# A change to a kernel

A Trainium2 kernel in raw Bass. Each change is traced through the code before it is run; then its result is given, and at the end why.

## The inputs

From the reference program:

~~~python
kernel_name = 'mk_prb_d1_jaxref_r4_5be171'
~~~

The reference program's inputs, by name, type and shape:

~~~text
L0_attn_x: float32 [8, 512, 256]
L0_attn_WQ: float32 [256, 256]
L0_attn_WK: float32 [256, 256]
L0_attn_WV: float32 [256, 256]
L0_attn_WO: float32 [256, 256]
L0_ffn_Wq: float32 [16, 256, 64]
L0_ffn_Wk: float32 [16, 256, 64]
L0_ffn_Wv: float32 [16, 8, 256, 64]
L0_ffn_Wo: float32 [16, 8, 64, 256]
L0_ffn_Wsel_v: float32 [16, 8, 256]
L0_ffn_Wsel_o: float32 [16, 8, 256]
L0_ffn_ln1_g: float32 [256]
L0_ffn_ln1_b: float32 [256]
L0_ffn_ln2_g: float32 [256]
L0_ffn_ln2_b: float32 [256]
L0_ffn_W1: float32 [256, 1024]
L0_ffn_b1: float32 [1024]
L0_ffn_W2: float32 [1024, 256]
L0_ffn_b2: float32 [256]
~~~

## The kernel

This version passes the check below. Parts that the changes do not touch are left out, as marked.

~~~python
from contextlib import ExitStack
import concourse.bass as bass
from concourse import mybir
B, S, D = 8, 512, 256
H = 16
CA = D // H
P, E = 64, 8
F = 1024
NROT = 32
HALF = NROT // 2
EPS = 1e-5
NP = 128
TT = S // NP
KC = D // NP
FC = F // NP
HP = H // 2
NQK = 4 * P
NA = 6 * CA
NPROJ = NQK + NA
EP = E // 2
G2 = 2 * E
STK = 6 * CA
BIG = 1e30
SIG_ONE = 17.4
JOBS = ([("proj", t) for t in range(TT)] + [("gt", "last"), ("pvb", "last"), ("pva", "last")]
# ... lines 26 to 29 left out
NJ = len(JOBS)
LATE = [j for j in JOBS if "last" in j]
EARLY = [j for j in JOBS if "last" not in j]
FIRST, INNER, TAIL = range(3)
UNITS = 16
FILL = {0: [("v", 0, 0)], 1: [("v", 0, 1)], 2: [("v", 0, 2)], 3: [("v", 0, 3)],
# ... lines 36 to 39 left out
X_T, X_GATE, X_S1T, X_F1, X_F2, X_WO, NX = 0, 2, 6, 8, 16, 20, 24
XB = 4
PRIME = 6
def unit(u):
    return u // 8, (u % 8) // 2, u % 2 == 1
def place(kind, job):
    if kind == FIRST:
        return EARLY.index(job)
    if kind == TAIL:
        return HP * NJ - len(LATE) + LATE.index(job)
    return JOBS.index(job) - len(LATE)
def o_place(kind, which, e):
    if kind == FIRST:
        return e
    if kind == TAIL:
        return (HP * 2 - 1) * EP + e
    return e - EP if which == "last" else e
def fill(kind, u):
    return [f for f in FILL[u] if kind == INNER or "last" not in f]
def build(nc, x, wqk, wv, wo, wsel, w_out, w1, w2, b1, rows, ident, ident_h, mask, sel, rope, rank, a_scratch, out):
    f32, bf16 = mybir.dt.float32, mybir.dt.bfloat16
    ALU, ACT, AX = mybir.AluOpType, mybir.ActivationFunctionType, mybir.AxisListType
    x_v = x.rearrange("b (t p) d -> b p t d", p=NP)
    out_v = out.rearrange("b (t p) d -> b p t d", p=NP)
    with ExitStack() as ctx:
        def sb(name, shape, dt=f32):
            return ctx.enter_context(nc.sbuf_tensor(name, shape, dt))
        def sem(name):
            return ctx.enter_context(nc.semaphore(name))
        first_dve = sb("first_dve", [1, 8])
        first_act = sb("first_act", [1, 16])
        ident_sb = sb("ident_sb", [NP, NP])
        ident_hb = sb("ident_hb", [NP, NP], bf16)
        mask_sb = sb("mask_sb", [NP, NP], bf16)
# ... lines 74 to 82 left out
        zero_hb = sb("zero_hb", [NP, S], bf16)
        wqk_sb = sb("wqk_sb", [NP, KC, NPROJ])
        wv_sb = sb("wv_sb", [NP, KC, 2 * E * P])
        wo_sb = sb("wo_sb", [NP, 2 * EP, D])
        x_sb = sb("x_sb", [NP, TT, D])
        xn = sb("xn", [NP, TT, D])
        xnT = sb("xnT", [NP, KC, S])
        stats = sb("stats", [NP, TT, 6])
        mv = sb("mv", [NP, TT, 2])
        var = sb("var", [NP, TT])
        root = sb("root", [NP, TT])
        rstd = sb("rstd", [NP, TT])
        logit = sb("logit", [NP, TT, 2 * H * E])
        sig = sb("sig", [NP, TT, 2 * H * E])
        gate = sb("gate", [NP, TT, 2 * H * E])
        pick = sb("pick", [NP, TT, 2 * H * E])
        best = sb("best", [NP, TT, 2 * H])
        s1 = sb("s1", [NP, TT, D])
        s1T = sb("s1T", [NP, KC, S])
        hT = sb("hT", [NP, FC, S])
        aT = sb("aT", [NP, KC, S])
        acc = sb("acc", [NP, TT, D])
        fin = sb("fin", [NP, TT, D])
        raw = sb("raw", [NP, TT, NPROJ])
        rot = sb("rot", [NP, 4, TT, 4, HALF])
        qT = sb("qT", [NP, S])
        kz = sb("kz", [NP, 2, S])
        part = sb("part", [NP, 4, TT, 3, CA], bf16)
        rest = sb("rest", [NP, 2, 4, TT, CA])
        stack = sb("stack", [NP, 4, TT, 6, CA], bf16)
# ... lines 113 to 115 left out
        v_sb = sb("v_sb", [NP, TT, 2, P])
        peak = sb("peak", [NP, UNITS])
        bias = sb("bias", [NP, UNITS])
        den = sb("den", [NP, 2, 2, TT])
        rden = sb("rden", [NP, 2, 2, TT])
        probs = sb("probs", [NP, 2, S])
        ptb = sb("ptb", [NP, TT, S])
        pta = sb("pta", [NP, TT, S])
        gs = sb("gs", [NP, 2, 3, TT, E])
        gpart = sb("gpart", [NP, 2, TT, 3, E], bf16)
        gT = sb("gT", [NP, S], bf16)
        oT = sb("oT", [NP, S])
# ... lines 128 to 130 left out
        bank = [ctx.enter_context(nc.psum_tensor(f"bank{i}", [NP, S], f32)) for i in range(8)]
        ybank = [bank[0], bank[1]]
        sbank = [bank[2], bank[3]]
        tbank = [bank[4], bank[5]]
# ... lines 135 to 139 left out
        wv_in = [sem("wv_in0"), sem("wv_in1")]
        wo_in = [sem("wo_in0"), sem("wo_in1")]
        a_stored = [sem("a_stored0"), sem("a_stored1")]
        a_in = sem("a_in")
        out_stored = sem("out_stored")
        zeroed = sem("zeroed")
        x_full = sem("x_full")
        x_free = [sem(f"x_free{i}") for i in range(XB)]
# ... lines 148 to 154 left out
        w_full = sem("w_full")
        w_free = [sem("w_free0"), sem("w_free1")]
# ... lines 157 to 159 left out
        v_ready = sem("v_ready")
        s_full = sem("s_full")
        bias_ready = sem("bias_ready")
        exp_done = sem("exp_done")
        a_scaled = sem("a_scaled")
        t_full = sem("t_full")
        t_free = sem("t_free")
        gpart_ready = sem("gpart_ready")
        o_done = sem("o_done")
        dve_step = sem("dve_step")
        batch_step = sem("batch_step")
        pool_step = sem("pool_step")
        block = ctx.enter_context(nc.Block())
        @block.sync
        def _(sp):
            for dst, src in ((ident_sb[:], ident), (ident_hb[:], ident_h), (mask_sb[:], mask), (sel_sb[:], sel),
                             (rope_sb[:], rope), (rank_sb[:], rank), (b1_sb[:], b1), (rows_sb[:], rows),
                             (wsel_sb[:], wsel), (w_out_sb[:], w_out), (w1_sb[:], w1), (w2_sb[:], w2)):
                sp.dma_start(dst, src).then_inc(consts_in, 16)
            with sp.Fori(0, B) as b:
                sp.wait_ge(batch_done, b + PRIME)
                sp.wait_ge(out_stored, b * 16 + PRIME)
                sp.dma_start(x_sb[:], x_v[bass.ds(b, 1), :, :, :].rearrange("b p t d -> p (b t) d")).then_inc(x_in, 16)
                with sp.Fori(0, HP) as p:
                    it = b * HP + p
                    sp.wait_ge(rope_ready, it + PRIME)
                    sp.dma_start(wqk_sb[:], wqk[bass.ds(p, 1), :, :, :].rearrange("o q k n -> (o q) k n")).then_inc(wqk_in, 16)
                    for j in range(2):
                        sp.wait_ge(v_ready, it * (2 * TT) + (j - 1) * TT + PRIME)
                        sp.dma_start(wv_sb[:, :, j * E * P:(j + 1) * E * P], wv[bass.ds(p, 1), :, :, j * E * P:(j + 1) * E * P].rearrange("o q k n -> (o q) k n")).then_inc(wv_in[j], 16)
                    for j in range(2):
                        sp.wait_ge(o_done, it * (2 * EP) + (j - 1) * EP + PRIME)
                        sp.dma_start(wo_sb[:, j * EP:(j + 1) * EP, :], wo[bass.ds(p, 1), :, j * EP:(j + 1) * EP, :].rearrange("o q k n -> (o q) k n")).then_inc(wo_in[j], 16)
                for j in range(2):
                    sp.wait_ge(a_stored[j], b * (HP * 16) + HP * 16 + PRIME)
                sp.dma_start(aT[:], a_scratch.rearrange("(k q) t -> q k t", q=NP)).then_inc(a_in, 16)
                sp.wait_ge(batch_done, b + 1 + PRIME)
                sp.dma_start(out_v[bass.ds(b, 1), :, :, :].rearrange("b p t d -> p (b t) d"), fin[:]).then_inc(out_stored, 16)
            sp.wait_ge(out_stored, B * 16 + PRIME)
        @block.gpsimd
        def _(pool):
            nc.gpsimd.memset(zero_hb[:], 0.0).then_inc(zeroed, 1)
            nc.gpsimd.memset(kz[:], 0.0).then_inc(zeroed, 1)
            nc.gpsimd.memset(gT[:], 0.0).then_inc(zeroed, 1)
            with pool.Fori(0, B) as b:
                def w_read(kind, b, p, job):
                    at = place(kind, job)
                    pool.wait_ge(w_free[at % 2], b * (HP * NJ // 2) + p * (NJ // 2) + at // 2 + 1 + PRIME)
                def pair(b, p, kind):
                    it = b * HP + p
                    n = 0
                    STEPS = 4
                    def made(ins):
                        nonlocal n
                        n += 1
                        ins.then_inc(pool_step, 1)
                        pool.wait_ge(pool_step, it * STEPS + n)
                    for t in (TT - 2, TT - 1):
                        w_read(kind, b, p, ("proj", t))
                    src = raw[:, :, NQK:NQK + 4 * CA].rearrange("q t (g c) -> q g t c", g=4)
                    zeros = zero_hb[:, 0:4 * TT * CA].rearrange("q (g t c) -> q g t c", g=4, t=TT)
                    made(nc.gpsimd.tensor_tensor(part[:, :, :, 0, :], src, zeros, ALU.add))
                    made(nc.gpsimd.tensor_tensor(rest[:, 0], src, part[:, :, :, 0, :], ALU.subtract))
                    made(nc.gpsimd.tensor_tensor(part[:, :, :, 1, :], rest[:, 0], zeros, ALU.add))
                    made(nc.gpsimd.tensor_tensor(part[:, :, :, 2, :], rest[:, 0], part[:, :, :, 1, :], ALU.subtract))
                    pq = part[:, 0:2].rearrange("q g t s c -> q (g t) s c")
                    pk = part[:, 2:4].rearrange("q g t s c -> q (g t) s c")
                    sq = stack[:, 0:2].rearrange("q g t s c -> q (g t) s c")
                    sk = stack[:, 2:4].rearrange("q g t s c -> q (g t) s c")
                    nc.gpsimd.tensor_tensor(sq[:, :, 0:3, :], pq[:, :, 0:1, :].to_broadcast([NP, 2 * TT, 3, CA]),
                                            zero_hb[:, 0:6 * TT * CA].rearrange("q (g s c) -> q g s c", s=3, c=CA), ALU.add).then_inc(stack_ready, 1)
                    nc.gpsimd.tensor_copy(sq[:, :, 3:5, :], pq[:, :, 1:2, :].to_broadcast([NP, 2 * TT, 2, CA])).then_inc(stack_ready, 1)
                    nc.gpsimd.tensor_copy(sq[:, :, 5, :], pq[:, :, 2, :]).then_inc(stack_ready, 1)
                    nc.gpsimd.tensor_copy(sk[:, :, 0:3, :], pk).then_inc(stack_ready, 1)
                    nc.gpsimd.tensor_copy(sk[:, :, 3:5, :], pk[:, :, 0:2, :]).then_inc(stack_ready, 1)
                    nc.gpsimd.tensor_copy(sk[:, :, 5, :], pk[:, :, 0, :]).then_inc(stack_ready, 1)
                    if kind == INNER:
                        w_read(kind, b, p, ("pva", "last"))
                    nc.gpsimd.tensor_tensor(va[:], raw[:, :, NQK + 4 * CA:], zero_hb[:, 0:TT * 2 * CA].rearrange("q (t c) -> q t c", t=TT), ALU.add).then_inc(va_ready, 1)
                pair(b, 0, FIRST)
                with pool.Fori(1, HP) as p:
                    pair(b, p, INNER)
        @block.tensor
        def _(pe):
            pe.wait_ge(consts_in, 12 * 16)
            pe.wait_ge(zeroed, 3)
            for i, s in enumerate((w_full, o_done, t_full)):
                nc.tensor.matmul(bank[7][:, 16 * i:16 * i + 16], zero_hb[:, 0:NP], zero_hb[:, 0:16], start=True, stop=True).then_inc(s, PRIME)
            with pe.Fori(0, B) as b:
                def x_bank(n):
                    pe.wait_ge(x_free[n % XB], b * (NX // XB) + n // XB + PRIME)
                    return xbank[n % XB]
                def x_read(n):
                    pe.wait_ge(x_free[n % XB], b * (NX // XB) + n // XB + 1 + PRIME)
                pe.wait_ge(xn_ready, b + 1)
                for k in range(KC):
                    o = x_bank(X_T + k)
# ... lines 257 to 271 left out
                def pair(b, p, kind):
                    it = b * HP + p
                    last_it = it - 1 if kind == INNER else b * HP + (HP - 1)
                    def w_bank(job):
                        at = place(kind, job)
                        pe.wait_ge(w_free[at % 2], b * (HP * NJ // 2) + p * (NJ // 2) + at // 2 + PRIME)
                        return wbank[at % 2]
                    def w_read(job):
                        at = place(kind, job)
                        pe.wait_ge(w_free[at % 2], b * (HP * NJ // 2) + p * (NJ // 2) + at // 2 + 1 + PRIME)
                    def v_job(j, t):
                        o = w_bank(("v", j, t))
                        if t == 0:
                            pe.wait_ge(wv_in[j], it * 16 + 16)
                        for k in range(KC):
                            mm = nc.tensor.matmul(o[:], xnT[:, k, t * NP:(t + 1) * NP], wv_sb[:, k, j * E * P:(j + 1) * E * P], start=k == 0, stop=k == KC - 1)
                        mm.then_inc(w_full, 1)
                    def scores(u):
                        j, qt, causal = unit(u)
                        pe.wait_ge(exp_done, it * UNITS + u - 1 + PRIME)
                        o = sbank[u % 2]
                        qs = slice(qt * NP, (qt + 1) * NP)
                        if causal:
                            nc.tensor.matmul(o[:, 0:(qt + 1) * NP], stackT[:, j, qs], stackT[:, 2 + j, 0:(qt + 1) * NP], start=True, stop=False)
                            mm = nc.tensor.matmul(o[:, qs], ident_hb[:], mask_sb[:], start=False, stop=True)
                        else:
                            mm = nc.tensor.matmul(o[:], qT[:, qs], kz[:, j, :], start=True, stop=True)
                        mm.then_inc(s_full, 1)
                    def turn(u):
                        j, qt, causal = unit(u)
                        pe.wait_ge(t_free, it * UNITS + u - 1 + PRIME)
                        if causal:
                            pe.wait_ge(a_scaled, it * 8 + u // 2 + 1)
                        else:
                            pe.wait_ge(exp_done, it * UNITS + u + 1 + PRIME)
                        for c in range(qt + 1 if causal else TT):
                            mm = nc.tensor.transpose(tbank[u % 2][:, c * NP:(c + 1) * NP], probs[:, u % 2, c * NP:(c + 1) * NP], ident_sb[:])
                        mm.then_inc(t_full, 1)
                    def attend(which):
                        j, of = (0, it) if which == "this" else (1, last_it)
                        o = w_bank(("gt", which))
                        pe.wait_ge(gpart_ready, of * 2 + j + 1)
                        for t in range(TT):
                            mm = nc.tensor.transpose(o.bitcast(bf16)[0:3 * E, t * NP:(t + 1) * NP], gpart[:, j, t].rearrange("q s e -> q (s e)"), ident_hb[:])
                        mm.then_inc(w_full, 1)
                        o = w_bank(("pvb", which))
                        pe.wait_ge(v_ready, of * (2 * TT) + TT * j + TT + PRIME)
                        pe.wait_ge(t_free, of * UNITS + 8 * j + 8 + PRIME)
                        for k in range(TT):
                            mm = nc.tensor.matmul(o[0:P, :], v_sb[:, k, j, :], ptb[:, k, :], start=k == 0, stop=k == TT - 1)
                        mm.then_inc(w_full, 1)
                        o = w_bank(("pva", which))
                        pe.wait_ge(va_ready, of + 1)
                        for k in range(TT):
                            mm = nc.tensor.matmul(o[0:CA, k * NP:S], va[:, k, j * CA:(j + 1) * CA], pta[:, k, k * NP:S], start=k == 0, stop=k == TT - 1)
                        mm.then_inc(w_full, 1)
                    def spread(which, e):
                        if e == 0:
                            w_read(("gt", which))
                        o = w_bank(("g", which, e))
                        nc.tensor.matmul(o[:], sel_sb[:, e, :], gT[:], start=True, stop=True).then_inc(w_full, 1)
                    def project(which, e):
                        j, of = (0, it) if which == "this" else (1, last_it)
                        w_read(("g", which, e))
                        if e == 0:
                            pe.wait_ge(wo_in[j], of * 16 + 16)
                        for t in range(TT):
                            mm = nc.tensor.matmul(ybank[t // 2][:, (t % 2) * D:(t % 2 + 1) * D], u_sb[:, e % 2, t * NP:(t + 1) * NP], wo_sb[:, j * EP + e, :], start=False, stop=False, skip_group_check=True)
                        mm.then_inc(o_done, 1)
# ... lines 341 to 392 left out
                    pair(b, p, INNER)
                pair(b, 0, TAIL)
                pe.wait_ge(exp_done, b * (HP * UNITS) + HP * UNITS + PRIME)
                pe.wait_ge(t_free, b * (HP * UNITS) + HP * UNITS + PRIME)
                pe.wait_ge(s1_ready, b + 1)
                for k in range(KC):
                    o = x_bank(X_S1T + k)
# ... lines 400 to 411 left out
                for t in range(TT):
# ... lines 413 to 415 left out
                    mm.then_inc(x_full, 1)
                pe.wait_ge(a_in, b * 16 + 16)
                for t in range(TT):
                    o = x_bank(X_WO + t)
# ... lines 420 to 422 left out
        @block.scalar
        def _(act):
            act.wait_ge(consts_in, 12 * 16)
            for i, s in enumerate((exp_done, t_free, *x_free, *w_free, *a_stored)):
                nc.scalar.activation(first_act[:, i:i + 1], ident_sb[0:1, 0:1], ACT.Copy).then_inc(s, PRIME)
            with act.Fori(0, B) as b:
                def roots(i):
                    act.wait_ge(var_ready, b * 3 + i + 1)
                    nc.scalar.activation(root[:], var[:], ACT.Sqrt).then_inc(root_ready, 1)
                roots(0)
                for k in range(KC):
                    act.wait_ge(x_full, b * NX + X_T + k + 1)
                    nc.scalar.activation(xnT[:, k, :], xbank[(X_T + k) % XB][:], ACT.Copy).then_inc(x_free[(X_T + k) % XB], 1)
                for t in range(TT):
                    act.wait_ge(x_full, b * NX + X_GATE + t + 1)
                    nc.scalar.activation(logit[:, t, :], xbank[(X_GATE + t) % XB][:, 0:2 * H * E], ACT.Copy).then_inc(x_free[(X_GATE + t) % XB], 1)
                for n in range(X_GATE, X_S1T):
                    act.wait_ge(x_free[n % XB], b * (NX // XB) + n // XB + 1 + PRIME)
                nc.scalar.activation(sig[:], logit[:], ACT.Sigmoid).then_inc(sig_ready, 1)
                def pair(b, p, kind):
                    it = b * HP + p
                    last_it = it - 1 if kind == INNER else b * HP + (HP - 1)
                    def drain(job, *copies):
                        at = place(kind, job)
                        act.wait_ge(w_full, b * (HP * NJ) + p * NJ + at + 1 + PRIME)
                        for dst, src in copies:
                            last = nc.scalar.activation(dst, src(wbank[at % 2]), ACT.Copy)
                        last.then_inc(w_free[at % 2], 1)
                    def exps(u):
                        j, qt, causal = unit(u)
                        w = (qt + 1) * NP if causal else S
                        act.wait_ge(bias_ready, it * UNITS + u + 1)
                        act.wait_ge(t_full, it * UNITS + u - 1 + PRIME)
                        nc.scalar.activation(probs[:, u % 2, 0:w], sbank[u % 2][:, 0:w], ACT.Exp, bias=bias[:, u:u + 1],
                                             scale=CA ** -0.5 if causal else P ** -0.5,
                                             accum_out=den[:, j, int(causal), qt:qt + 1]).then_inc(exp_done, 1)
                    def turned(u):
                        j, qt, causal = unit(u)
                        act.wait_ge(t_full, it * UNITS + u + 1 + PRIME)
                        n = qt + 1 if causal else TT
                        dst = pta if causal else ptb
                        nc.scalar.activation(dst[:, 0:n, qt * NP:(qt + 1) * NP], tbank[u % 2][:, 0:n * NP].rearrange("q (c m) -> q c m", m=NP),
                                             ACT.Copy).then_inc(t_free, 1)
                    def attend(which):
                        j = 0 if which == "this" else 1
                        drain(("gt", which), (gT[0:3 * E, :], lambda o: o.bitcast(bf16)[0:3 * E, 0:S]))
                        drain(("pvb", which), (oT[0:P, :], lambda o: o[0:P, :]), (oT[P:NP, :], lambda o: o[0:P, :]))
                        of = it if which == "this" else last_it
                        act.wait_ge(a_stored[j], of * 16 + PRIME)
                        drain(("pva", which), (a_st[:, j, :], lambda o: o[0:CA, :]))
                        at = place(kind, ("pva", which))
                        act.wait_ge(w_free[at % 2], b * (HP * NJ // 2) + p * (NJ // 2) + at // 2 + 1 + PRIME)
                        row = p * (2 * CA) if which == "this" else (HP * 2 - 1) * CA if kind == TAIL else p * (2 * CA) - CA
                        rows = a_scratch[row:row + CA, :] if isinstance(row, int) else a_scratch[bass.ds(row, CA), :]
                        act.dma_start(rows, a_st[:, j, :]).then_inc(a_stored[j], 16)
                    if kind == TAIL:
                        attend("last")
                        return
                    for t in range(TT):
                        drain(("proj", t), (raw[:, t, :], lambda o: o[:, 0:NPROJ]))
                    if kind == INNER:
                        attend("last")
                    drain(("qt", 0), (qT[:], lambda o: o[:]))
                    drain(("kt", 0), (kz[0:P, 0, :], lambda o: o[0:P, :]), (kz[P:NP, 1, :], lambda o: o[P:NP, :]))
                    for i, name in enumerate(("sq", "sk")):
                        drain((name, 0), (stackT[:, 2 * i:2 * i + 2, :], lambda o: o.bitcast(bf16)[0:STK, :].rearrange("q (g s) -> q g s", g=2)))
                    exps(0)
                    for u in range(UNITS):
                        if u + 1 < UNITS:
                            exps(u + 1)
                        if u == 8:
                            attend("this")
                        turned(u)
# ... lines 496 to 509 left out
        def _(dve):
            BSTEPS, PSTEPS = 41, 36
# ... lines 512 to 515 left out
            with dve.Fori(0, B) as b:
                nb = 0
                def made(ins):
                    nonlocal nb
                    nb += 1
                    ins.then_inc(batch_step, 1)
                    dve.wait_ge(batch_step, b * BSTEPS + nb)
# ... lines 523 to 540 left out
                def row(i):
                    return rows_sb[:, i:i + 1, :].to_broadcast([NP, TT, D])
# ... lines 543 to 566 left out
                def pair(b, p, kind):
                    it = b * HP + p
                    n_p = 0
                    def step(ins):
                        nonlocal n_p
                        n_p += 1
                        ins.then_inc(dve_step, 1)
                        dve.wait_ge(dve_step, it * PSTEPS + n_p)
                    def w_filled(job):
                        at = place(kind, job)
                        dve.wait_ge(w_full, b * (HP * NJ) + p * NJ + at + 1 + PRIME)
                        return wbank[at % 2], w_free[at % 2]
                    def w_read(job):
                        at = place(kind, job)
                        dve.wait_ge(w_free[at % 2], b * (HP * NJ // 2) + p * (NJ // 2) + at // 2 + 1 + PRIME)
                    def v_gate(j, t):
                        o, free = w_filled(("v", j, t))
                        g = gates[:, t, 0, j * E:(j + 1) * E].unsqueeze(2).to_broadcast([NP, E, P])
                        nc.vector.tensor_tensor(vm[:, t % 2, :].rearrange("q (e c) -> q e c", e=E), o[:].rearrange("q (e c) -> q e c", e=E), g, ALU.mult).then_inc(free, 1)
                        w_read(("v", j, t))
                        nc.vector.tensor_reduce(v_sb[:, t, j, :], vm[:, t % 2, :].rearrange("q (e c) -> q c e", e=E), AX.X, ALU.add).then_inc(v_ready, 1)
                    def row_peak(u):
                        j, qt, causal = unit(u)
                        dve.wait_ge(s_full, it * UNITS + u + 1)
                        step(nc.vector.tensor_reduce(peak[:, u:u + 1], sbank[u % 2][:, 0:(qt + 1) * NP if causal else S], AX.X, ALU.max))
                        nc.vector.tensor_scalar(bias[:, u:u + 1], peak[:, u:u + 1], -(CA ** -0.5 if causal else P ** -0.5), None, ALU.mult).then_inc(bias_ready, 1)
                    def scale_probs(u):
                        j, qt, causal = unit(u)
                        w = (qt + 1) * NP
                        dve.wait_ge(exp_done, it * UNITS + u + 1 + PRIME)
                        step(nc.vector.reciprocal(rden[:, j, 1, qt:qt + 1], den[:, j, 1, qt:qt + 1]))
                        nc.vector.tensor_scalar(probs[:, u % 2, 0:w], probs[:, u % 2, 0:w], rden[:, j, 1, qt:qt + 1], None, ALU.mult).then_inc(a_scaled, 1)
                    def gate_parts(j):
                        dve.wait_ge(exp_done, it * UNITS + 8 * j + 7 + PRIME)
                        step(nc.vector.reciprocal(rden[:, j, 0, :], den[:, j, 0, :]))
                        step(nc.vector.tensor_tensor(gs[:, j, 0], gates[:, :, 1, j * E:(j + 1) * E], rden[:, j, 0, :].unsqueeze(2).to_broadcast([NP, TT, E]), ALU.mult))
                        step(nc.vector.tensor_copy(gpart[:, j, :, 0, :], gs[:, j, 0]))
                        step(nc.vector.tensor_tensor(gs[:, j, 1], gs[:, j, 0], gpart[:, j, :, 0, :], ALU.subtract))
                        step(nc.vector.tensor_copy(gpart[:, j, :, 1, :], gs[:, j, 1]))
                        nc.vector.tensor_tensor(gpart[:, j, :, 2, :], gs[:, j, 1], gpart[:, j, :, 1, :], ALU.subtract).then_inc(gpart_ready, 1)
                    def u_gate(which, e):
                        if e == 0:
                            w_read(("pvb", which))
                        o, free = w_filled(("g", which, e))
                        dve.wait_ge(o_done, b * (HP * 2 * EP) + p * (2 * EP) + o_place(kind, which, e) - 1 + PRIME)
                        nc.vector.tensor_tensor(u_sb[:, e % 2, :], o[:], oT[:], ALU.mult).then_inc(free, 1)
                    if kind == TAIL:
                        for e in range(EP):
                            u_gate("last", e)
                        return
                    step(nc.vector.tensor_copy(gates[:], gate[:].rearrange("q t (v n) -> q t v n", v=2)[:, :, :, bass.ds(p * G2, G2)]))
# ... lines 618 to 627 left out
                    nc.vector.tensor_tensor(a, rot[:, 0], rot[:, 1], ALU.subtract)
                    nc.vector.tensor_tensor(c, rot[:, 2], rot[:, 3], ALU.add).then_inc(rope_ready, 1)
                    if kind == INNER:
                        u_gate("last", 0)
                        u_gate("last", 1)
                    row_peak(0)
                    for u in range(UNITS):
                        if u + 1 < UNITS:
                            row_peak(u + 1)
                        if unit(u)[2]:
                            scale_probs(u)
                        for what, which, *e in fill(kind, u):
                            if what == "v":
                                v_gate(which, *e)
                            elif what == "g":
                                u_gate(which, *e)
                        if u % 8 == 7:
                            gate_parts(u // 8)
                    assert n_p == PSTEPS, n_p
                pair(b, 0, FIRST)
                with dve.Fori(1, HP) as p:
                    pair(b, p, INNER)
                pair(b, 0, TAIL)
                dve.wait_ge(o_done, b * (HP * 2 * EP) + HP * 2 * EP + PRIME)
                for i, y in enumerate(ybank):
                    nc.vector.tensor_tensor(s1[:, 2 * i:2 * i + 2, :], y[:].rearrange("q (t d) -> q t d", t=2), xn[:, 2 * i:2 * i + 2, :], ALU.add).then_inc(y_free, 1)
                dve.wait_ge(y_free, b * 2 + 2 + PRIME)
                made(normalize(s1, s1, 1))
                made(nc.vector.tensor_tensor(s1[:], s1[:], row(0), ALU.mult))
                nc.vector.tensor_tensor(s1[:], s1[:], row(1), ALU.add).then_inc(s1_ready, 1)
                dve.wait_ge(s1_ready, b + 1)
                for t in range(TT):
# ... lines 660 to 672 left out
def kernel(**inputs):
# ... lines 674 to 679 left out
    def chunks(w):
        return np.ascontiguousarray(w.reshape(-1, NP, w.shape[1]).transpose(1, 0, 2))
    f = "L0_ffn_"
    cols = []
# ... lines 684 to 711 left out
    args = [nc.dram_tensor("in_" + k, v.shape, mb.dt.from_np(v.dtype), kind="ExternalInput").ap() for k, v in arrays.items()]
    scratch = nc.dram_tensor("a_scratch", (D, S), mb.dt.float32, kind="Internal").ap()
    out = nc.dram_tensor("out", (B, S, D), mb.dt.float32, kind="ExternalOutput").ap()
# ... lines 715 to 718 left out
~~~

## The check

Each version is built for the chip and then run in the instruction-level simulator with its race detector on. The run must end, and the outputs must be finite and agree with the reference within bounds. A version can fail by a data race, a semaphore race, a deadlock, NaN or inf, wrong values, a read of memory that it has not written, or a refusal by the build. The simulator fills memory that was never written with NaN and refuses most reads of bytes that still belong to an earlier tile.

## Change 1, to the kernel above

~~~diff
--- before.py
+++ after.py
@@ -58,6 +58,7 @@
     return [f for f in FILL[u] if kind == INNER or "last" not in f]
 def build(nc, x, wqk, wv, wo, wsel, w_out, w1, w2, b1, rows, ident, ident_h, mask, sel, rope, rank, a_scratch, out):
     f32, bf16 = mybir.dt.float32, mybir.dt.bfloat16
+    f32r = mybir.dt.float32r
     ALU, ACT, AX = mybir.AluOpType, mybir.ActivationFunctionType, mybir.AxisListType
     x_v = x.rearrange("b (t p) d -> b p t d", p=NP)
     out_v = out.rearrange("b (t p) d -> b p t d", p=NP)
@@ -67,6 +68,8 @@
         def sem(name):
             return ctx.enter_context(nc.semaphore(name))
         first_dve = sb("first_dve", [1, 8])
+        first_pool = sb("first_pool", [1, 8])
+        primer = sb("primer", [1, 8])
         first_act = sb("first_act", [1, 16])
         ident_sb = sb("ident_sb", [NP, NP])
         ident_hb = sb("ident_hb", [NP, NP], bf16)
@@ -83,10 +86,14 @@
         zero_hb = sb("zero_hb", [NP, S], bf16)
         wqk_sb = sb("wqk_sb", [NP, KC, NPROJ])
         wv_sb = sb("wv_sb", [NP, KC, 2 * E * P])
+        wv_h = sb("wv_h", [NP, KC, 2 * E * P], f32r)
+        wv_l = sb("wv_l", [NP, KC, 2 * E * P], f32r)
         wo_sb = sb("wo_sb", [NP, 2 * EP, D])
         x_sb = sb("x_sb", [NP, TT, D])
         xn = sb("xn", [NP, TT, D])
         xnT = sb("xnT", [NP, KC, S])
+        xnT_h = sb("xnT_h", [NP, KC, S], f32r)
+        xnT_l = sb("xnT_l", [NP, KC, S], f32r)
         stats = sb("stats", [NP, TT, 6])
         mv = sb("mv", [NP, TT, 2])
         var = sb("var", [NP, TT])
@@ -97,16 +104,17 @@
         gate = sb("gate", [NP, TT, 2 * H * E])
         pick = sb("pick", [NP, TT, 2 * H * E])
         best = sb("best", [NP, TT, 2 * H])
-        s1 = sb("s1", [NP, TT, D])
-        s1T = sb("s1T", [NP, KC, S])
+        s1 = logit
+        s1T = sig[:].rearrange("q t n -> q (t n)").rearrange("q (k s) -> q k s", k=KC)
+        aT = pick[:].rearrange("q t n -> q (t n)").rearrange("q (k s) -> q k s", k=KC)
         hT = sb("hT", [NP, FC, S])
-        aT = sb("aT", [NP, KC, S])
         acc = sb("acc", [NP, TT, D])
         fin = sb("fin", [NP, TT, D])
         raw = sb("raw", [NP, TT, NPROJ])
         rot = sb("rot", [NP, 4, TT, 4, HALF])
-        qT = sb("qT", [NP, S])
-        kz = sb("kz", [NP, 2, S])
+        q_s = sb("q_s", [NP, 2, S], f32r)
+        k_h = sb("k_h", [NP, 2, S], f32r)
+        k_l = sb("k_l", [NP, 2, S], f32r)
         part = sb("part", [NP, 4, TT, 3, CA], bf16)
         rest = sb("rest", [NP, 2, 4, TT, CA])
         stack = sb("stack", [NP, 4, TT, 6, CA], bf16)
@@ -119,8 +127,11 @@
         den = sb("den", [NP, 2, 2, TT])
         rden = sb("rden", [NP, 2, 2, TT])
         probs = sb("probs", [NP, 2, S])
-        ptb = sb("ptb", [NP, TT, S])
-        pta = sb("pta", [NP, TT, S])
+        v_hl = sb("v_hl", [NP, TT, 2, 2 * P], f32r)
+        ptb_h = sb("ptb_h", [NP, TT, S], f32r)
+        ptb_l = sb("ptb_l", [NP, TT, S], f32r)
+        o_low = sb("o_low", [P, S])
+        pta = hT[:, 0:TT, :]
         gs = sb("gs", [NP, 2, 3, TT, E])
         gpart = sb("gpart", [NP, 2, TT, 3, E], bf16)
         gT = sb("gT", [NP, S], bf16)
@@ -163,7 +174,13 @@
         exp_done = sem("exp_done")
         a_scaled = sem("a_scaled")
         t_full = sem("t_full")
-        t_free = sem("t_free")
+        t_free = [sem("t_free_expert"), sem("t_free_causal")]
+        t_high = sem("t_high")
+        half_out = sem("half_out")
+        wv_split = [sem("wv_split0"), sem("wv_split1")]
+        xnT_high = sem("xnT_high")
+        xnT_split = sem("xnT_split")
+        v_split = sem("v_split")
         gpart_ready = sem("gpart_ready")
         o_done = sem("o_done")
         dve_step = sem("dve_step")
@@ -185,21 +202,23 @@
                     sp.wait_ge(rope_ready, it + PRIME)
                     sp.dma_start(wqk_sb[:], wqk[bass.ds(p, 1), :, :, :].rearrange("o q k n -> (o q) k n")).then_inc(wqk_in, 16)
                     for j in range(2):
-                        sp.wait_ge(v_ready, it * (2 * TT) + (j - 1) * TT + PRIME)
+                        sp.wait_ge(wv_split[j], it + PRIME)
                         sp.dma_start(wv_sb[:, :, j * E * P:(j + 1) * E * P], wv[bass.ds(p, 1), :, :, j * E * P:(j + 1) * E * P].rearrange("o q k n -> (o q) k n")).then_inc(wv_in[j], 16)
                     for j in range(2):
                         sp.wait_ge(o_done, it * (2 * EP) + (j - 1) * EP + PRIME)
                         sp.dma_start(wo_sb[:, j * EP:(j + 1) * EP, :], wo[bass.ds(p, 1), :, j * EP:(j + 1) * EP, :].rearrange("o q k n -> (o q) k n")).then_inc(wo_in[j], 16)
                 for j in range(2):
                     sp.wait_ge(a_stored[j], b * (HP * 16) + HP * 16 + PRIME)
-                sp.dma_start(aT[:], a_scratch.rearrange("(k q) t -> q k t", q=NP)).then_inc(a_in, 16)
+                sp.dma_start(aT, a_scratch.rearrange("(k q) t -> q k t", q=NP)).then_inc(a_in, 16)
                 sp.wait_ge(batch_done, b + 1 + PRIME)
                 sp.dma_start(out_v[bass.ds(b, 1), :, :, :].rearrange("b p t d -> p (b t) d"), fin[:]).then_inc(out_stored, 16)
             sp.wait_ge(out_stored, B * 16 + PRIME)
         @block.gpsimd
         def _(pool):
             nc.gpsimd.memset(zero_hb[:], 0.0).then_inc(zeroed, 1)
-            nc.gpsimd.memset(kz[:], 0.0).then_inc(zeroed, 1)
+            nc.gpsimd.memset(first_pool[:], 0.0).then_inc(zeroed, 1)
+            for i, s in enumerate(wv_split):
+                nc.gpsimd.memset(primer[:, i:i + 1], 0.0).then_inc(s, PRIME)
             nc.gpsimd.memset(gT[:], 0.0).then_inc(zeroed, 1)
             with pool.Fori(0, B) as b:
                 def w_read(kind, b, p, job):
@@ -208,12 +227,23 @@
                 def pair(b, p, kind):
                     it = b * HP + p
                     n = 0
-                    STEPS = 4
+                    STEPS = 8
                     def made(ins):
                         nonlocal n
                         n += 1
                         ins.then_inc(pool_step, 1)
                         pool.wait_ge(pool_step, it * STEPS + n)
+                    def split_wv(j):
+                        cols = slice(j * E * P, (j + 1) * E * P)
+                        pool.wait_ge(wv_in[j], it * 16 + 16)
+                        pool.wait_ge(v_ready, it * (2 * TT) + (j - 1) * TT + PRIME)
+                        made(nc.gpsimd.tensor_tensor(wv_h[:, :, cols], wv_sb[:, :, cols], zero_hb[:, None, :].to_broadcast([NP, KC, E * P]), ALU.add))
+                        nc.gpsimd.tensor_tensor(wv_l[:, :, cols], wv_sb[:, :, cols], wv_h.bitcast(f32)[:, :, cols], ALU.subtract).then_inc(wv_split[j], 1)
+                    def split_v(j):
+                        pool.wait_ge(v_ready, it * (2 * TT) + TT * j + TT + PRIME)
+                        made(nc.gpsimd.tensor_tensor(v_hl[:, :, j, 0:P], v_sb[:, :, j, :], zero_hb[:, 0:TT * P].rearrange("q (t c) -> q t c", t=TT), ALU.add))
+                        nc.gpsimd.tensor_tensor(v_hl[:, :, j, P:2 * P], v_sb[:, :, j, :], v_hl.bitcast(f32)[:, :, j, 0:P], ALU.subtract).then_inc(v_split, 1)
+                    split_wv(0)
                     for t in (TT - 2, TT - 1):
                         w_read(kind, b, p, ("proj", t))
                     src = raw[:, :, NQK:NQK + 4 * CA].rearrange("q t (g c) -> q g t c", g=4)
@@ -235,7 +265,16 @@
                     nc.gpsimd.tensor_copy(sk[:, :, 5, :], pk[:, :, 0, :]).then_inc(stack_ready, 1)
                     if kind == INNER:
                         w_read(kind, b, p, ("pva", "last"))
+                    split_wv(1)
                     nc.gpsimd.tensor_tensor(va[:], raw[:, :, NQK + 4 * CA:], zero_hb[:, 0:TT * 2 * CA].rearrange("q (t c) -> q t c", t=TT), ALU.add).then_inc(va_ready, 1)
+                    split_v(0)
+                    split_v(1)
+                    assert n == STEPS, n
+                for k in range(KC):
+                    pool.wait_ge(x_free[(X_T + k) % XB], b * (NX // XB) + 1 + PRIME)
+                    nc.gpsimd.tensor_tensor(xnT_h[:, k, :], xnT[:, k, :], zero_hb[:], ALU.add).then_inc(xnT_high, 1)
+                    pool.wait_ge(xnT_high, b * KC + k + 1)
+                    nc.gpsimd.tensor_tensor(xnT_l[:, k, :], xnT[:, k, :], xnT_h.bitcast(f32)[:, k, :], ALU.subtract).then_inc(xnT_split, 1)
                 pair(b, 0, FIRST)
                 with pool.Fori(1, HP) as p:
                     pair(b, p, INNER)
@@ -245,6 +284,13 @@
             pe.wait_ge(zeroed, 3)
             for i, s in enumerate((w_full, o_done, t_full)):
                 nc.tensor.matmul(bank[7][:, 16 * i:16 * i + 16], zero_hb[:, 0:NP], zero_hb[:, 0:16], start=True, stop=True).then_inc(s, PRIME)
+            def three(out, chunks):
+                n = 0
+                for lh, ll, rh, rl in chunks:
+                    for lhs, rhs in ((lh, rh), (lh, rl), (ll, rh)):
+                        n += 1
+                        last = nc.tensor.matmul(out, lhs, rhs, start=n == 1, stop=n == 3 * len(chunks))
+                return last
             with pe.Fori(0, B) as b:
                 def x_bank(n):
                     pe.wait_ge(x_free[n % XB], b * (NX // XB) + n // XB + PRIME)
@@ -282,10 +328,10 @@
                     def v_job(j, t):
                         o = w_bank(("v", j, t))
                         if t == 0:
-                            pe.wait_ge(wv_in[j], it * 16 + 16)
-                        for k in range(KC):
-                            mm = nc.tensor.matmul(o[:], xnT[:, k, t * NP:(t + 1) * NP], wv_sb[:, k, j * E * P:(j + 1) * E * P], start=k == 0, stop=k == KC - 1)
-                        mm.then_inc(w_full, 1)
+                            pe.wait_ge(wv_split[j], it + 1 + PRIME)
+                            pe.wait_ge(xnT_split, b * KC + KC)
+                        three(o[:], [(xnT_h[:, k, t * NP:(t + 1) * NP], xnT_l[:, k, t * NP:(t + 1) * NP],
+                                      wv_h[:, k, j * E * P:(j + 1) * E * P], wv_l[:, k, j * E * P:(j + 1) * E * P]) for k in range(KC)]).then_inc(w_full, 1)
                     def scores(u):
                         j, qt, causal = unit(u)
                         pe.wait_ge(exp_done, it * UNITS + u - 1 + PRIME)
@@ -295,11 +341,12 @@
                             nc.tensor.matmul(o[:, 0:(qt + 1) * NP], stackT[:, j, qs], stackT[:, 2 + j, 0:(qt + 1) * NP], start=True, stop=False)
                             mm = nc.tensor.matmul(o[:, qs], ident_hb[:], mask_sb[:], start=False, stop=True)
                         else:
-                            mm = nc.tensor.matmul(o[:], qT[:, qs], kz[:, j, :], start=True, stop=True)
+                            nc.tensor.matmul(o[:], q_s[:, j, qs], k_h[:, j, :], start=True, stop=False)
+                            mm = nc.tensor.matmul(o[:], q_s[:, j, qs], k_l[:, j, :], start=False, stop=True)
                         mm.then_inc(s_full, 1)
                     def turn(u):
                         j, qt, causal = unit(u)
-                        pe.wait_ge(t_free, it * UNITS + u - 1 + PRIME)
+                        pe.wait_ge(t_free[u % 2], it * (UNITS // 2) + u // 2 + PRIME)
                         if causal:
                             pe.wait_ge(a_scaled, it * 8 + u // 2 + 1)
                         else:
@@ -315,13 +362,15 @@
                             mm = nc.tensor.transpose(o.bitcast(bf16)[0:3 * E, t * NP:(t + 1) * NP], gpart[:, j, t].rearrange("q s e -> q (s e)"), ident_hb[:])
                         mm.then_inc(w_full, 1)
                         o = w_bank(("pvb", which))
-                        pe.wait_ge(v_ready, of * (2 * TT) + TT * j + TT + PRIME)
-                        pe.wait_ge(t_free, of * UNITS + 8 * j + 8 + PRIME)
+                        pe.wait_ge(v_split, of * 2 + j + 1)
+                        pe.wait_ge(t_free[0], of * (UNITS // 2) + 4 * j + 4 + PRIME)
                         for k in range(TT):
-                            mm = nc.tensor.matmul(o[0:P, :], v_sb[:, k, j, :], ptb[:, k, :], start=k == 0, stop=k == TT - 1)
+                            nc.tensor.matmul(o[:], v_hl[:, k, j, :], ptb_h[:, k, :], start=k == 0, stop=False)
+                            mm = nc.tensor.matmul(o[:], v_hl[:, k, j, :], ptb_l[:, k, :], start=False, stop=k == TT - 1)
                         mm.then_inc(w_full, 1)
                         o = w_bank(("pva", which))
                         pe.wait_ge(va_ready, of + 1)
+                        pe.wait_ge(t_free[1], of * (UNITS // 2) + 4 * j + 4 + PRIME)
                         for k in range(TT):
                             mm = nc.tensor.matmul(o[0:CA, k * NP:S], va[:, k, j * CA:(j + 1) * CA], pta[:, k, k * NP:S], start=k == 0, stop=k == TT - 1)
                         mm.then_inc(w_full, 1)
@@ -393,7 +442,8 @@
                     pair(b, p, INNER)
                 pair(b, 0, TAIL)
                 pe.wait_ge(exp_done, b * (HP * UNITS) + HP * UNITS + PRIME)
-                pe.wait_ge(t_free, b * (HP * UNITS) + HP * UNITS + PRIME)
+                for free in t_free:
+                    pe.wait_ge(free, b * (HP * UNITS // 2) + HP * UNITS // 2 + PRIME)
                 pe.wait_ge(s1_ready, b + 1)
                 for k in range(KC):
                     o = x_bank(X_S1T + k)
@@ -423,7 +473,7 @@
         @block.scalar
         def _(act):
             act.wait_ge(consts_in, 12 * 16)
-            for i, s in enumerate((exp_done, t_free, *x_free, *w_free, *a_stored)):
+            for i, s in enumerate((exp_done, *t_free, *x_free, *w_free, *a_stored)):
                 nc.scalar.activation(first_act[:, i:i + 1], ident_sb[0:1, 0:1], ACT.Copy).then_inc(s, PRIME)
             with act.Fori(0, B) as b:
                 def roots(i):
@@ -442,12 +492,12 @@
                 def pair(b, p, kind):
                     it = b * HP + p
                     last_it = it - 1 if kind == INNER else b * HP + (HP - 1)
-                    def drain(job, *copies):
+                    def drain(job, *copies, done=None):
                         at = place(kind, job)
                         act.wait_ge(w_full, b * (HP * NJ) + p * NJ + at + 1 + PRIME)
                         for dst, src in copies:
                             last = nc.scalar.activation(dst, src(wbank[at % 2]), ACT.Copy)
-                        last.then_inc(w_free[at % 2], 1)
+                        last.then_inc(w_free[at % 2] if done is None else done, 1)
                     def exps(u):
                         j, qt, causal = unit(u)
                         w = (qt + 1) * NP if causal else S
@@ -460,13 +510,13 @@
                         j, qt, causal = unit(u)
                         act.wait_ge(t_full, it * UNITS + u + 1 + PRIME)
                         n = qt + 1 if causal else TT
-                        dst = pta if causal else ptb
+                        dst = pta if causal else ptb_h
                         nc.scalar.activation(dst[:, 0:n, qt * NP:(qt + 1) * NP], tbank[u % 2][:, 0:n * NP].rearrange("q (c m) -> q c m", m=NP),
-                                             ACT.Copy).then_inc(t_free, 1)
+                                             ACT.Copy).then_inc(t_free[1] if causal else t_high, 1)
                     def attend(which):
                         j = 0 if which == "this" else 1
                         drain(("gt", which), (gT[0:3 * E, :], lambda o: o.bitcast(bf16)[0:3 * E, 0:S]))
-                        drain(("pvb", which), (oT[0:P, :], lambda o: o[0:P, :]), (oT[P:NP, :], lambda o: o[0:P, :]))
+                        drain(("pvb", which), (o_low[:], lambda o: o[P:NP, :]), done=half_out)
                         of = it if which == "this" else last_it
                         act.wait_ge(a_stored[j], of * 16 + PRIME)
                         drain(("pva", which), (a_st[:, j, :], lambda o: o[0:CA, :]))
@@ -482,8 +532,8 @@
                         drain(("proj", t), (raw[:, t, :], lambda o: o[:, 0:NPROJ]))
                     if kind == INNER:
                         attend("last")
-                    drain(("qt", 0), (qT[:], lambda o: o[:]))
-                    drain(("kt", 0), (kz[0:P, 0, :], lambda o: o[0:P, :]), (kz[P:NP, 1, :], lambda o: o[P:NP, :]))
+                    drain(("qt", 0), (q_s[0:P, 0, :], lambda o: o[0:P, :]), (q_s[0:P, 1, :], lambda o: o[P:NP, :]), done=half_out)
+                    drain(("kt", 0), *((k_h[h * P:(h + 1) * P, j, :], lambda o, j=j: o[j * P:(j + 1) * P, :]) for h in range(2) for j in range(2)), done=half_out)
                     for i, name in enumerate(("sq", "sk")):
                         drain((name, 0), (stackT[:, 2 * i:2 * i + 2, :], lambda o: o.bitcast(bf16)[0:STK, :].rearrange("q (g s) -> q g s", g=2)))
                     exps(0)
@@ -585,6 +635,17 @@
                         nc.vector.tensor_tensor(vm[:, t % 2, :].rearrange("q (e c) -> q e c", e=E), o[:].rearrange("q (e c) -> q e c", e=E), g, ALU.mult).then_inc(free, 1)
                         w_read(("v", j, t))
                         nc.vector.tensor_reduce(v_sb[:, t, j, :], vm[:, t % 2, :].rearrange("q (e c) -> q c e", e=E), AX.X, ALU.add).then_inc(v_ready, 1)
+                    def low_half(n):
+                        dve.wait_ge(half_out, b * (HP * 4) + p * 4 + n + 1)
+                    def o_sum(which):
+                        o, free = w_filled(("pvb", which))
+                        low_half(2 if which == "this" else -1 if kind == INNER else HP * 4 - 1)
+                        nc.vector.tensor_tensor(oT[0:P, :], o[0:P, :], o_low[:], ALU.add)
+                        nc.vector.tensor_tensor(oT[P:NP, :], o[0:P, :], o_low[:], ALU.add).then_inc(free, 1)
+                    def t_low(u):
+                        qs = slice((u // 2) % TT * NP, ((u // 2) % TT + 1) * NP)
+                        dve.wait_ge(t_high, it * (UNITS // 2) + u // 2 + 1)
+                        nc.vector.tensor_tensor(ptb_l[:, :, qs], tbank[0][:].rearrange("q (c m) -> q c m", m=NP), ptb_h.bitcast(f32)[:, :, qs], ALU.subtract).then_inc(t_free[0], 1)
                     def row_peak(u):
                         j, qt, causal = unit(u)
                         dve.wait_ge(s_full, it * UNITS + u + 1)
@@ -611,6 +672,7 @@
                         dve.wait_ge(o_done, b * (HP * 2 * EP) + p * (2 * EP) + o_place(kind, which, e) - 1 + PRIME)
                         nc.vector.tensor_tensor(u_sb[:, e % 2, :], o[:], oT[:], ALU.mult).then_inc(free, 1)
                     if kind == TAIL:
+                        o_sum("last")
                         for e in range(EP):
                             u_gate("last", e)
                         return
@@ -628,6 +690,19 @@
                     nc.vector.tensor_tensor(a, rot[:, 0], rot[:, 1], ALU.subtract)
                     nc.vector.tensor_tensor(c, rot[:, 2], rot[:, 3], ALU.add).then_inc(rope_ready, 1)
                     if kind == INNER:
+                        o_sum("last")
+                    o, free = w_filled(("qt", 0))
+                    low_half(0)
+                    for j in range(2):
+                        last = nc.vector.tensor_tensor(q_s[P:NP, j, :], o[j * P:(j + 1) * P, :], q_s.bitcast(f32)[0:P, j, :], ALU.subtract)
+                    last.then_inc(free, 1)
+                    o, free = w_filled(("kt", 0))
+                    low_half(1)
+                    for h in range(2):
+                        for j in range(2):
+                            last = nc.vector.tensor_tensor(k_l[h * P:(h + 1) * P, j, :], o[j * P:(j + 1) * P, :], k_h.bitcast(f32)[0:P, j, :], ALU.subtract)
+                    last.then_inc(free, 1)
+                    if kind == INNER:
                         u_gate("last", 0)
                         u_gate("last", 1)
                     row_peak(0)
@@ -637,10 +712,14 @@
                         if unit(u)[2]:
                             scale_probs(u)
                         for what, which, *e in fill(kind, u):
-                            if what == "v":
+                            if what == "attend":
+                                o_sum(which)
+                            elif what == "v":
                                 v_gate(which, *e)
                             elif what == "g":
                                 u_gate(which, *e)
+                        if not unit(u)[2]:
+                            t_low(u)
                         if u % 8 == 7:
                             gate_parts(u // 8)
                     assert n_p == PSTEPS, n_p
~~~

### Trace

1. The hunks, in diff order.
- f32r is named. `first_pool` and `primer` are new.
- `wv_h/wv_l`, `xnT_h/xnT_l` are new f32r buffers.
- `s1`, `s1T`, `aT` become aliases of `logit`, `sig`, `pick`.
- `qT`, `kz` become `q_s`, `k_h`, `k_l`. `ptb` becomes `ptb_h/ptb_l`, `v_hl` and `o_low` are new, and `pta` becomes `hT[:, 0:TT, :]`.
- `t_free` becomes a pair of semaphores. `t_high`, `half_out`, `wv_split`, `xnT_high`, `xnT_split`, `v_split` are new.
- SP: the `wv` load waits on `wv_split`.
- Pool: the `kz` memset is replaced; `wv_split` is primed; `split_wv`, `split_v` and an `xnT` split loop are added; STEPS is 8.
- PE: `three`, scores, turn, pvb, pva and the tail waits change.
- ACT: priming, `drain(done=)`, `turned`, `attend`, and the qt/kt drains change.
- DVE: `o_sum`, `t_low`, and the low halves of q and k are added.

2. Space. Removed: s1, s1T, aT 12 KiB; qT 2; kz 4; ptb and pta 16; 34 KiB in all. Added: wv 16, xnT 8, q/k 12, v_hl 4, ptb_h/l 16, o_low 2, about 58 KiB. The growth is about 24 KiB. The declarations on lines 74 to 82 and others are left out, so the total cannot be formed. This stays a residual risk.

3. Alias shapes. `logit` is [128, 4, 2·16·8=256], which equals `s1`'s [128, 4, 256]. `sig` and `pick` flatten to 1024 = 2·512, so both views are legal.

4. Alias lifetimes. Is `logit` still live when `s1` is written? ACT's Sigmoid reads it before `sig_ready`, and the DVE `s1` write follows every pair. In the next batch ACT writes `logit` only after `x_full` for X_GATE, which PE issues after `xn_ready`, which DVE raises after its earlier batch. `sig` is consumed by the gating before the pairs, and PE reads `s1T` in the FFN before it issues the next X_GATE. `aT` is loaded after both `a_stored` totals, long after the routing that uses `pick`. The lines that use these at the batch ends are partly left out; the printed chain shows no overlap.

5. `pta` in `hT`. Does F2 still read `hT` when ACT writes `pta`? `turned` waits on `t_full`, raised by a PE transpose behind the F2 matmuls; the Trainium skill's TensorE page says matmuls start and complete in program order. In the other direction, the TAIL pva matmuls precede F1 on PE. Every pta block read, `pta[:, k, k*NP:S]`, is written, since unit qt writes chunks 0..qt at columns qt. Closed.

6. Zeroing. `zeroed` still totals 3 (zero_hb, first_pool, gT). Pool's first new read of `zero_hb` is in the xnT loop, behind `x_free[...] >= b*6+1+PRIME`. That increment follows an ACT copy of a PE result, and PE waited `zeroed >= 3`. So the memset is ordered across Q7 cores too. The old zero padding is unneeded: q_s and k_h/k_l are filled on all 128 partitions by two halves.

7. xnT split. Each k: high, wait `xnT_high >= 2b+k+1`, low, inc `xnT_split`. PE waits 2b+2. For b=1 the loop rewrites `xnT_h`, last read by v jobs of batch 0; Pool's preceding `split_v(1)` waited for all eight v_ready steps of the pair, so those matmuls are done. Closed.

8. wv split. For it=0, SP waits 6 (primed by Pool), loads; Pool waits `wv_in` 16 and v_ready 2 (j=0) or 6 (j=1). For it=1: v_ready 10 and 14, that is, four and eight v jobs of pair 0 reduced, so `wv_h/l` are free. PE waits `it+1+PRIME`; SP's next load waits the same count, after Pool's reads. `made` counts 2+4+2 = 8 = STEPS.

9. v split. PE's pvb waits `of*2+j+1`: 1 for "this", 2 for "last" in pair 0. Can `split_v(1)` overwrite v_hl while "last" reads it? It waits on v jobs j=1 of the new pair, and those v jobs follow attend("last") on PE if JOBS keeps v after it; the printed JOBS start with proj, gt, pvb, pva last. Can DVE overwrite v_sb early? attend waits `v_split` first, ahead of the next v jobs of that j. Closed.

10. `half_out`. Per batch ACT gives FIRST: qt 1, kt 2, this 3; p=1: last 4, qt 5, kt 6, this 7; TAIL: 32. DVE waits `b*32+p*4+n+1`: FIRST 1, 2, 3; p=1 with n=-1 gives 4, then 5, 6, 7; TAIL n=31 gives 32. All match, and ACT is the only source.

11. Bank release. With `done=half_out`, ACT does not raise `w_free`; DVE raises it once for pvb, qt, kt. Each job keeps one increment. ACT reads before DVE through `half_out`, so no same-bank pair is loose. u_gate's `w_read(("pvb", which))` now also waits out DVE's own oT writes. Do scores see the low halves? If qt, kt, sq, sk run in that order, sq and sk reuse the banks, so PE has already waited for DVE's release; their exact order is in left-out lines.

12. Operands. `o[j*P:...]` is PSUM and `q_s.bitcast(f32)[0:P]` is SBUF: one PSUM input each, and no two SBUF inputs start in different quadrants. Pool operands are all SBUF. PE's f32r operands are written through f32r-typed tiles by Pool, ACT or DVE. The Trainium skill does not say what else f32r needs.

13. Transposes. `turn(u)` waits `t_free[u%2] >= it*8+u//2+6`: u=0: 6; u=2: 7 after t_low(0); u=14: 13. Odd units are causal and freed by ACT. DVE's t_low waits `t_high` it*8+u//2+1. pvb "this" waits 4+6, units 0, 2, 4, 6; pva now waits the causal four. ptb_l for unit 8 is written after ACT's turned(8), which follows ACT's wait for pva, so after pvb. Closed.

14. Does DVE's added waiting make a cycle? ACT does `exps(9)`, attend("this"), turned(8). DVE at u=8 does row_peak(9) before o_sum, provided "attend" sits in FILL[8], as ACT's `u == 8` indicates; gate_parts(0) was done at u=7. t_low(8) comes after. No cycle there. At INNER start, o_sum("last") needs t_low(14) and split_v(1) of the previous pair, both past. Next DVE takes qt and kt before `u_gate("last", 0)`. If JOBS placed g last 0 before qt, PE would stall. That order is left out, and nothing printed shows it.

15. Arithmetic. `three` sums hh, hl, lh over KC. Scores give (qh+ql)·kh + (qh+ql)·kl. pvb puts v_h products on partitions 0–63 and v_l products on 64–127; o_sum adds them into both halves of oT. o_low is rewritten only after PE reused the pvb bank. PSTEPS is unchanged, since no new DVE line calls `step`.

16. Weighing. No fault is met in the printed lines. Residual risks are the space total and the left-out job order. The riskiest new access is DVE's read of the qt/kt/pvb bank beside ACT's, closed by `dve.wait_ge(half_out, b * (HP * 4) + p * 4 + n + 1)`. The forecast is that the version passes.

Verdict before the run: it passes the check (chance of passing: 77 in 100).

### Result

The version passed the check.

## Why change 1 passed

A near version failed with a data race:

~~~text
RaceCondition: Single-core race (core 0)
READ(wv_h) without proper synchronization with prior op WRITE(wv_h) which is Pool instruction #15, but this READ is only synchronized with Pool instructions through #13.
Prior Instruction I-183 :  PL TensorTensor wait:S[v_ready]>=R[Pool_tmp_180] out=[dt.float32r@wv_h_set:[[2048, 128], [1024, 2], [1, 512]]] in=[dt.float32@wv_sb_set:[[2048, 128], [1024, 2], [1, 512]], dt.bfloat16@zero_hb_set:[[512, 128], [0, 2], [1, 512]]] op=AluOpType.add  update:S[pool_step]++1
[cut]
~~~

From that version to this one:

~~~diff
--- before.py
+++ after.py
@@ -179,4 +179,5 @@
         half_out = sem("half_out")
         wv_split = [sem("wv_split0"), sem("wv_split1")]
+        xnT_high = sem("xnT_high")
         xnT_split = sem("xnT_split")
         v_split = sem("v_split")
@@ -227,5 +228,5 @@
                     it = b * HP + p
                     n = 0
-                    STEPS = 10
+                    STEPS = 8
                     def made(ins):
                         nonlocal n
@@ -243,10 +244,4 @@
                         made(nc.gpsimd.tensor_tensor(v_hl[:, :, j, 0:P], v_sb[:, :, j, :], zero_hb[:, 0:TT * P].rearrange("q (t c) -> q t c", t=TT), ALU.add))
                         nc.gpsimd.tensor_tensor(v_hl[:, :, j, P:2 * P], v_sb[:, :, j, :], v_hl.bitcast(f32)[:, :, j, 0:P], ALU.subtract).then_inc(v_split, 1)
-                    if kind == FIRST:
-                        for k in range(KC):
-                            pool.wait_ge(x_free[(X_T + k) % XB], b * (NX // XB) + 1 + PRIME)
-                            made(nc.gpsimd.tensor_tensor(xnT_h[:, k, :], xnT[:, k, :], zero_hb[:], ALU.add))
-                            nc.gpsimd.tensor_tensor(xnT_l[:, k, :], xnT[:, k, :], xnT_h.bitcast(f32)[:, k, :], ALU.subtract).then_inc(xnT_split, 1)
-                        n = 0
                     split_wv(0)
                     for t in (TT - 2, TT - 1):
@@ -275,4 +270,10 @@
                     split_v(0)
                     split_v(1)
+                    assert n == STEPS, n
+                for k in range(KC):
+                    pool.wait_ge(x_free[(X_T + k) % XB], b * (NX // XB) + 1 + PRIME)
+                    nc.gpsimd.tensor_tensor(xnT_h[:, k, :], xnT[:, k, :], zero_hb[:], ALU.add).then_inc(xnT_high, 1)
+                    pool.wait_ge(xnT_high, b * KC + k + 1)
+                    nc.gpsimd.tensor_tensor(xnT_l[:, k, :], xnT[:, k, :], xnT_h.bitcast(f32)[:, k, :], ALU.subtract).then_inc(xnT_split, 1)
                 pair(b, 0, FIRST)
                 with pool.Fori(1, HP) as p:
~~~

The place where it could most easily break is the Pool engine's own read-after-write on the high halves: each low half reads what the Pool instruction before it wrote.

In this version each such pair is ordered by a count that stays unique. `made` waits `pool_step` at `it * STEPS + n`, with n running 1 to 8 and `assert n == STEPS, n`. The xnT pair has its own semaphore and the wait `pool.wait_ge(xnT_high, b * KC + k + 1)`.

In the near version the FIRST pair ran two xnT steps through `made`, raising `pool_step` twice, then set `n = 0`. The next `made`, in `split_wv(0)`, therefore waited for `it * STEPS + 1`, a value that the xnT increments had already met. The `wv_l` subtract could start with the `wv_h` write unfinished. The message fits this, though the part shown does not name the reading instruction: the write is Pool #15, the read is synchronized only through #13, and the write carries `S[pool_step]++1`. The reset left each wait of that pair two below the count of steps made; with `it` at 0, STEPS of 10 played no part in it.

The rule, that a Pool instruction must be ordered after the completion of the Pool write that it reads, is shown by the message; the skill's GPSIMD page states it, with a wait on the producer's completion, for partitions that a different core wrote.

The trace in hindsight. The forecast was right. Steps 7 and 8 decided it: separate `xnT_high` waits of `2b+k+1`, and `made` at 2+4+2 = 8 = STEPS. Step 7 did not say that the xnT pair's place outside `made` is what keeps `pool_step` exact.



Steps 2, 4, 9, 11 and 14 rested partly on left-out lines: the space total, the batch-end reads, the order of JOBS and the content of FILL. The pass settles the doubts on space, job order and FILL for the simulator and build. Step 12's open point on f32r operands is settled for the build and simulator only; the chip is not run.

To carry over. When steps are added to a Pool sequence that waits on its own running semaphore count, check that every increment is counted in the wait values and that no reset of the counter lets an earlier increment meet a later wait.
